# A change to a kernel

A Trainium2 kernel in raw Bass for eight cores. Each change is traced through the code before it is run; then its result is given, and at the end why.

## The inputs

From the reference program:

~~~python
kernel_name = 'mk_sandwich_d1_jaxref_1024_6fd208'
def setup_inputs(seed: int = 0):
    np.random.seed(seed)
    _w = jnp.asarray
    def _L0_attn_setup():
        import jax, jax.numpy as jnp
        import numpy as np
        _DENSE_LOCAL_W = 32
        _DYADIC = [48, 64, 96, 128, 192, 256, 384, 512, 768, 1024, 1536]
        OFFSETS = sorted(set(range(_DENSE_LOCAL_W + 1)) | set(_DYADIC))
        B, N, D, H = (2, 4096, 1024, 16)
        HD = D // H
        NEG = -1e+30
        def _shift(t, o):
            if o == 0:
                return t
            n = t.shape[2]
            return jnp.pad(t, ((0, 0), (0, 0), (o, 0), (0, 0)))[:, :, :n]
        key = jax.random.key(seed)
        ks = jax.random.split(key, 9)
        alphas = jnp.linspace(0.2, 2.0, H)
        delta = jnp.log1p(jnp.asarray(OFFSETS, dtype=jnp.float32))
        pos_bias = -delta[:, None] * alphas[None, :]
        return {'x': jax.random.normal(ks[0], (B, N, D), jnp.float32), 'qkv_w': jax.random.normal(ks[1], (3 * D, D), jnp.float32) * 0.02, 'qkv_b': jax.random.normal(ks[2], (3 * D,), jnp.float32) * 0.01, 'out_w': jax.random.normal(ks[3], (D, D), jnp.float32) * 0.02, 'out_b': jnp.zeros((D,), jnp.float32), 'gate_w': jax.random.normal(ks[4], (D, D), jnp.float32) * 0.02, 'gate_b': jnp.zeros((D,), jnp.float32), 'pos_bias': pos_bias, 'scale_embed': jax.random.normal(ks[5], (len(OFFSETS), HD), jnp.float32) * 0.02, 'if_gain': 1.0 + jax.random.normal(ks[6], (H,), jnp.float32) * 0.05}
    _L0_attn_in = _L0_attn_setup()
    def _L0_ffn_setup():
        import jax, jax.numpy as jnp
        import numpy as np
        OUT_FEATURES = 512
        IN_FEATURES = 512
        def _unfold_tt(G1, G2):
            W = jnp.einsum('abcd,cefg->abefdg', G1, G2)
            return W.reshape(OUT_FEATURES, IN_FEATURES)
        key = jax.random.key(seed)
        ks = jax.random.split(key, 5)
        std = np.sqrt(2.0 / IN_FEATURES).astype(np.float32)
        x = jax.random.normal(ks[0], (8, 4096, 2 * IN_FEATURES), dtype=jnp.float32)
        G1_R = jax.random.uniform(ks[1], (1, 32, 4, 32), jnp.float32, -std, std)
        G2_R = jax.random.uniform(ks[2], (4, 16, 1, 16), jnp.float32, -std, std)
        G1_I = jax.random.uniform(ks[3], (1, 32, 4, 32), jnp.float32, -std, std)
        G2_I = jax.random.uniform(ks[4], (4, 16, 1, 16), jnp.float32, -std, std)
        bias_real = jnp.zeros((OUT_FEATURES,), jnp.float32)
        bias_imag = jnp.zeros((OUT_FEATURES,), jnp.float32)
        return {'x': x, 'G1_R': G1_R, 'G2_R': G2_R, 'G1_I': G1_I, 'G2_I': G2_I, 'bias_real': bias_real, 'bias_imag': bias_imag}
    _L0_ffn_in = _L0_ffn_setup()
    _d = {
        "L0_attn_x": _L0_attn_in["x"],
        "L0_attn_qkv_w": _L0_attn_in["qkv_w"],
        "L0_attn_qkv_b": _L0_attn_in["qkv_b"],
        "L0_attn_out_w": _L0_attn_in["out_w"],
        "L0_attn_out_b": _L0_attn_in["out_b"],
        "L0_attn_gate_w": _L0_attn_in["gate_w"],
        "L0_attn_gate_b": _L0_attn_in["gate_b"],
        "L0_attn_pos_bias": _L0_attn_in["pos_bias"],
        "L0_attn_scale_embed": _L0_attn_in["scale_embed"],
        "L0_attn_if_gain": _L0_attn_in["if_gain"],
        "L0_ffn_G1_R": _L0_ffn_in["G1_R"],
        "L0_ffn_G2_R": _L0_ffn_in["G2_R"],
        "L0_ffn_G1_I": _L0_ffn_in["G1_I"],
        "L0_ffn_G2_I": _L0_ffn_in["G2_I"],
        "L0_ffn_bias_real": _L0_ffn_in["bias_real"],
        "L0_ffn_bias_imag": _L0_ffn_in["bias_imag"],
    }
    _x0 = _d["L0_attn_x"]
    _d["L0_attn_x"] = jax.random.normal(jax.random.fold_in(jax.random.key(seed), 1), (2, 8192, 1024), dtype=_x0.dtype)
    del _x0
    return _d
~~~

## The kernel

This version passes the check below. Parts that the changes do not touch are left out, as marked.

~~~python
import contextlib
from collections import defaultdict
import numpy as np
import concourse.bass as bass
import concourse.mybir as mybir
from concourse.bass_utils import run_bass_kernel_spmd
F32 = mybir.dt.float32
F16 = mybir.dt.float16
AF = mybir.ActivationFunctionType
ALU = mybir.AluOpType
AX = mybir.AxisListType
B, N, D, H, HD = 2, 8192, 1024, 16, 64
TOK, HALO, TOT = 2048, 1536, 3584
NG = TOT // 512
NQ = TOK // 128
NU = 16
DENSE = list(range(33))
DYAD = [48, 64, 96, 128, 192, 256, 384, 512, 768, 1024, 1536]
OIDX = {o: i for i, o in enumerate(DENSE + DYAD)}
SLOT_OFF = [32 - s for s in range(33)] + [48] + \
           [256, 192, 128, 64] + [1536, 1024, 512] + [384, 96] + [768]
NS = len(SLOT_OFF)
CGROUPS = [(34, 4, 40, 2), (38, 3, 0, 16), (41, 2, 36, 9), (43, 1, 24, 1)]
LRUN, CRUN = 49, 47
WK = 112
ROW = H * WK
SKEW = ROW + 16
PIMG = 128 * 29696
NEG = -30000.0
CC = 48 + 128 + NS
ENGINES = ("sync", "tensor", "vector", "scalar", "gpsimd")
class Queues:
    def __init__(self):
        self.q = {e: [] for e in ENGINES}
        self.count = defaultdict(int)
    def op(self, eng, fn, *waits, done=True):
        tok = None
        if done:
            self.count[eng] += 1
            tok = (eng, self.count[eng])
        self.q[eng].append((fn, waits, tok, 1))
        return tok
    def dma(self, eng, slot, out, in_, *waits):
        self.count[slot] += 16
        tok = (slot, self.count[slot])
        self.q[eng].append((lambda e: e.dma_start(out=out, in_=in_), waits, tok, 16))
        return tok
    def emit(self, nc, stack):
        sems = {s: stack.enter_context(nc.semaphore("s_" + s)) for s in self.count}
        with nc.Block() as block:
            for eng in ENGINES:
                def body(e, ops=self.q[eng]):
                    seen = {}
                    for fn, waits, tok, amount in ops:
                        for w in waits:
                            if w is not None and seen.get(w[0], 0) < w[1]:
                                e.wait_ge(sems[w[0]], w[1])
                                seen[w[0]] = w[1]
                        if fn is None:
                            continue
                        ins = fn(e)
                        if tok is not None:
                            ins.then_inc(sems[tok[0]], amount)
                on_engine(block, eng)(body)
def on_engine(block, eng):
    return {"sync": block.sync, "tensor": block.tensor, "vector": block.vector,
            "scalar": block.scalar, "gpsimd": block.gpsimd}[eng]
def sv(h, off, *dims, p0=0, np_=128):
    pitch = h.shape[1]
    return bass.AP(h, p0 * pitch + off, [[pitch, np_]] + [list(d) for d in dims])
def build_program():
    nc = bass.Bass("TRN2", target_bir_lowering=False)
    t = {}
    def din(name, shape, dtype=F32):
        t[name] = nc.dram_tensor(name, shape, dtype, kind="ExternalInput")
    def dint(name, shape, dtype=F16):
        t[name] = nc.dram_tensor(name, shape, dtype, kind="Internal")
# ... lines 78 to 86 left out
    t["out"] = nc.dram_tensor("out", [TOK, D], F32, kind="ExternalOutput")
# ... lines 88 to 95 left out
    op, dma = qs_.op, qs_.dma
    def sb(name, cols, dtype=F16):
        return es.enter_context(nc.sbuf_tensor(name, [128, cols], dtype))
    rk = sb("rk", 8 * TOT)
    rq = sb("rq", 8 * TOK)
    ry = sb("ry", 5 * 4096)
    rw0, rw1, rw2 = sb("rw0", 8192), sb("rw1", 8192), sb("rw2", 8192)
    rx = sb("rx", 3 * 1024, F32)
# ... lines 104 to 106 left out
    idb = sb("idb", 128)
# ... lines 108 to 113 left out
    ps = es.enter_context(nc.psum_tensor("ps", [128, 4096], F32))
    ph = ps.bitcast(F16)
    kbc, qbc, gbc, vbc, hifg = (cst[:, 8 * i:8 * i + 8] for i in range(5))
    epsc = stt_[:, 95:96]
    bank = [None] * 8
    cl = dma("scalar", "cl", cst[:], t["consts"].ap())
# ... lines 120 to 122 left out
    def constants():
        op("vector", lambda e: e.tensor_copy(idb[:], cst[:, 48:176]), cl)
        op("vector", lambda e: e.tensor_scalar(seb[:], cst[:, 176:176 + NS], 8.0, None, ALU.mult))
        op("vector", lambda e: e.tensor_scalar(qbc, qbc, 0.125, None, ALU.mult))
        op("vector", lambda e: e.tensor_scalar(gbc, gbc, 0.5, None, ALU.mult))
        return op("vector", lambda e: e.tensor_scalar(hifg, hifg, 0.5, None, ALU.mult))
    xtok, xfree = {}, {}
    XB = [rx[:, i * 1024:(i + 1) * 1024] for i in range(3)] + [rv.bitcast(F32)[:, 0:1024]]
    XB += [rw1.bitcast(F32)[:, i * 1024:(i + 1) * 1024] for i in range(4)]
    def xr(tt):
        return XB[tt] if tt < 8 else XB[tt % 4]
    def x_load(tt):
        if tt < NG * 4:
            i = tt if tt < 8 else tt % 4
            xtok[tt] = dma("sync", f"xa{i}", xr(tt),
                           bass.AP(t["xs"], tt * 128 * D, [[D, 128], [1, D]]), xfree.get(tt))
    wkt, wqt, gts = {}, {}, []
    for i in range(8):
        x_load(i)
    def w_load(dst, name, n, *waits):
        c = 8192 // n
        return {i: dma("gpsimd", f"{name}{i}", dst[:, i * c:(i + 1) * c], t[name].ap()[i], *waits) for i in range(n)}
    def w_part(dst, name, i, *waits):
        return dma("gpsimd", f"{name}{i}", dst[:, i * 2048:(i + 1) * 2048], t[name].ap()[i], *waits)
    rqf = rq.bitcast(F32)
    GOFF = [oc * 1024 + 256 for oc in (5, 4)]
# ... lines 149 to 151 left out
    wkt[3] = w_part(rw0, "wk", 3)
    def g_load(ri, *waits):
        gts.append((dma("gpsimd", f"ga{ri}", sv(rqf, GOFF[ri], [128, 4], [1, 128]),
                        bass.AP(t["g1"], ri * 4 * 128 * 128, [[128, 128], [128 * 128, 4], [1, 128]]), *waits),
                    dma("gpsimd", f"gb{ri}", sv(rqf, GOFF[ri] + 512, [1, 64]), t["g2"].ap()[ri])))
    for ri in range(2):
# ... lines 158 to 166 left out
    def zero_fill(tok):
        if zeros:
            name, o, n = zeros.pop(0)
            src = sv(zt, 0, [0, n // 1024], [1, 1024])
            zl[0] = dma("scalar", "zero", bass.AP(t[name], o, [[n, 128], [1, n]]), src, z0, tok)
    AOFF, TOFF = 7 * 1024 + 256, 6 * 1024 + 256
# ... lines 173 to 175 left out
    wst = {"tok": None, "free": [None, None], "n": 0}
# ... lines 177 to 201 left out
    ysl = [(rw2, 0), (rw2, 4096)] + [(ry, i * 4096) for i in range(5)]
    def stats(src0, src1, base, *waits):
        st = [stt_[:, base:base + 6], stt_[:, base + 6:base + 12]]
        op("vector", lambda e: e.bn_stats(st[0], src0), *waits, done=False)
        b1 = op("vector", lambda e: e.bn_stats(st[1], src1))
        a = op("vector", lambda e: e.bn_aggr(stt_[:, base + 12:base + 14], stt_[:, base:base + 12]), b1)
        return a
    def ln_1(tt):
        x = xr(tt)
        base = (tt % 2) * 16
        a = stats(x[:, 0:512], x[:, 512:1024], base, xtok[tt])
        return op("scalar", lambda e: e.activation(stt_[:, base + 14:base + 15], stt_[:, base + 13:base + 14],
                                                   AF.Sqrt, bias=epsc), a, y1t_tok.get(tt - 2))
# ... lines 215 to 236 left out
        dst = sv(yt, yo + (tt % 4) * 128, [512, 8], [1, 128])
        src = sv(ph, 3 * 1024, [128, 8], [1, 128])
# ... lines 239 to 244 left out
    def pj_bank():
        b = pjn[0] % pjbanks[0]
        pjn[0] += 1
        return b
    def fm_chunk(w, wt, g, oc, evict):
        b = pj_bank()
        yt, yo = ysl[g]
        for ic in range(8):
            wof = (oc // 2) * 2048 + ic * 256 + (oc % 2) * 128
            mm = op("tensor", lambda e, ic=ic, wof=wof: e.matmul(
                ps[:, b * 512:(b + 1) * 512], w[:, wof:wof + 128],
                yt[:, yo + ic * 512:yo + (ic + 1) * 512], start=(ic == 0), stop=(ic == 7)),
                wt[oc // 2], bank[b], *(y1tok[4 * g + j] for j in range(4)), done=(ic == 7))
        bank[b] = evict(ps[:, b * 512:(b + 1) * 512], mm)
        return mm
    def k_chunk(g, oc):
        def ev(src, mm):
            kev[g, oc] = op("scalar", lambda e: e.activation(
                rk[:, oc * TOT + g * 512:oc * TOT + (g + 1) * 512], src, AF.Identity, bias=kbc[:, oc:oc + 1]), mm, cc)
            return kev[g, oc]
        return fm_chunk(rw0, wkt, g, oc, ev)
    def q_chunk(g, oc):
        def ev(src, mm):
            qev[g, oc] = op("scalar", lambda e: e.activation(
                rq[:, oc * TOK + (g - 3) * 512:oc * TOK + (g - 2) * 512], src, AF.Identity,
                bias=qbc[:, oc:oc + 1], scale=0.125), mm, cc, *((wst["tok"], *wst["free"]) if g >= 4 else ()))
            return qev[g, oc]
        return fm_chunk(rw1, wqt, g, oc, ev)
    def v_chunk(tt, half, eng):
        g, s = tt // 4, tt % 2
        b = pj_bank()
        src = ps[:, b * 512:(b + 1) * 512]
# ... lines 277 to 282 left out
        dst = rv[:, s * 1024 + half * 512:s * 1024 + (half + 1) * 512]
        if eng == "scalar":
            bank[b] = op("scalar", lambda e: e.copy(dst, src), mm, vst[s])
        else:
            bank[b] = op("vector", lambda e: e.tensor_copy(dst, src), mm, vst[s])
        vtok[tt, half] = bank[b]
        if half == 1:
            vst[s] = dma("scalar", f"v{s}", bass.AP(t["vimg"], tt * 128 * D, [[D, 128], [1, D]]),
                         rv[:, s * 1024:(s + 1) * 1024], vtok[tt, 0], vtok[tt, 1])
            vdone[tt] = vst[s]
# ... lines 293 to 298 left out
    def qk_pair():
        b = 4 + 2 * (qkn[0] % 2)
        qkn[0] += 1
        return b
    def evict(eng, dst, src, *waits):
        if eng == "scalar":
            return op("scalar", lambda e: e.copy(dst, src), *waits)
        return op(eng, lambda e: e.tensor_copy(dst, src), *waits)
    def s_chunk(b, slot, c8, eng, mm):
        dst = sv(rs, slot * ROW + c8 * 8, [16, WK], [2, 4], [1, 2])
        src = sv(ps, b * 512, [1, WK], [WK, 4], [512, 2])
        bank[b] = bank[b + 1] = evict(eng, dst, src, mm, rsfree[slot])
        return bank[b]
    def local_chunk(qt, c8, eng):
        slot = (rsn[0] // 2) % 2
        rsn[0] += 1
# ... lines 315 to 317 left out
        for hpl in range(4):
            hp = 4 * c8 + hpl
            for hb in range(2):
                for r in range(2):
                    mm = op("tensor", lambda e, hp=hp, hpl=hpl, hb=hb, r=r: e.matmul(
                        ps[hb * 64:(hb + 1) * 64, (b + r) * 512 + hpl * WK:(b + r) * 512 + (hpl + 1) * WK],
                        rq[r * 64:(r + 1) * 64, hp * TOK + n0 + hb * 64:hp * TOK + n0 + hb * 64 + 64],
                        rk[r * 64:(r + 1) * 64, hp * TOT + HALO + n0 + hb * 64 - 48:
                           hp * TOT + HALO + n0 + hb * 64 + 64],
                        start=True, stop=True, tile_position=(r * 64, hb * 64)),
                        bank[b], bank[b + 1], kev[g, hp], qev[g, hp], done=(hpl == 3 and hb == 1 and r == 1))
        rstok[c8] = s_chunk(b, slot, c8, eng, mm)
        if c8 == 1:
            for hb in range(2):
                rsfree[slot] = dma("sync", f"s{slot}",
                                   bass.AP(t["simg"], (qt * 128 + hb * 64) * SKEW, [[ROW, 64], [1, ROW]]),
                                   rs[hb * 64:(hb + 1) * 64, slot * ROW:(slot + 1) * ROW], rstok[0], rstok[1])
            sdone[qt] = rsfree[slot]
    sq = {}
# ... lines 337 to 351 left out
    for n, (chunk, g, oc) in enumerate(work):
        tt = 4 + n // 2
# ... lines 354 to 360 left out
        mm = chunk(g, oc)
        if n % 4 == 3:
# ... lines 363 to 365 left out
            if 1 <= k < 5:
                wqt[k - 1] = w_part(rw1, "wq", k - 1, mm, y1t_tok[3 + k])
            if k >= 3:
                zero_fill(mm)
        if chunk is k_chunk:
            lastk = mm
        elif oc == 7:
# ... lines 373 to 375 left out
    lastq = mm
    assert not zeros
    vst[0] = vst[1] = y1t_tok[NG * 4 - 1]
    wvt.update(w_load(rw0, "wv", 2, lastk))
    wgt = {}
    LB = [rw1[:, i * 784:(i + 1) * 784] for i in range(2)]
    CB = [rw1[:, 1568 + i * 752:1568 + (i + 1) * 752] for i in range(2)]
    PM = [rw1[:, 3072 + i * 704:3072 + (i + 1) * 704] for i in range(2)]
    PP = [rw1[:, 4480 + i * 704:4480 + (i + 1) * 704] for i in range(2)]
    QS = [rw1[:, 5888 + i * 704:5888 + (i + 1) * 704] for i in range(3)] + \
         [rt[:, i * 704:(i + 1) * 704] for i in range(2)] + [rx.bitcast(F16)[:, 4864:4864 + 704]]
    TB = [rx[:, i * 704:(i + 1) * 704] for i in range(2)]
    TH = [rx[:, 2048 + i * 512:2048 + (i + 1) * 512] for i in range(2)]
    NQS = len(QS)
    qsfree = [lastq] * NQS
    qstok = {}
    s1done, pdone, scat = {}, {}, {}
    gath = {}
    def coarse_qk(u, c8):
# ... lines 395 to 397 left out
        for hpl in range(4):
            hp = 4 * c8 + hpl
            for k in range(2):
                for r in range(2):
                    mm = op("tensor", lambda e, hp=hp, hpl=hpl, k=k, r=r: e.matmul(
                        ps[k * 64:(k + 1) * 64, (b + r) * 512 + hpl * WK:(b + r) * 512 + (hpl + 1) * WK],
                        sv(rq, hp * TOK + 2 * u + k, [32, 64], p0=r * 64, np_=64),
                        sv(rk, hp * TOT + 2 * u + k, [32, WK], p0=r * 64, np_=64),
                        start=True, stop=True, tile_position=(r * 64, k * 64)),
                        bank[b], bank[b + 1], kev[6, 7], qev[6, 7], done=(hpl == 3 and k == 1 and r == 1))
        rstok[c8] = s_chunk(b, slot, c8, "scalar", mm)
        if c8 == 1:
            rsfree[slot] = dma("scalar", f"s{slot}", bass.AP(t["cimg"], u * 128 * ROW, [[ROW, 128], [1, ROW]]),
                               rs[:, slot * ROW:(slot + 1) * ROW], rstok[0], rstok[1])
            cdone[u] = rsfree[slot]
        return mm
    def coarse_qs(u):
        b = qk_pair()
        for hp in range(8):
            for k in range(2):
                for r in range(2):
                    mm = op("tensor", lambda e, hp=hp, k=k, r=r: e.matmul(
                        ps[k * 64:(k + 1) * 64, (b + r) * 512 + hp * NS:(b + r) * 512 + (hp + 1) * NS],
                        sv(rq, hp * TOK + 2 * u + k, [32, 64], p0=r * 64, np_=64),
                        seb[r * 64:(r + 1) * 64, :], start=True, stop=True, tile_position=(r * 64, k * 64)),
                        bank[b], bank[b + 1], cc, done=(hp == 7 and k == 1 and r == 1))
        s = u % NQS
        dst = sv(QS[s].tensor, QS[s].offset, [NS, 2], [2 * NS, 8], [1, NS])
        src = sv(ps, b * 512, [512, 2], [NS, 8], [1, NS])
        bank[b] = bank[b + 1] = qstok[u] = evict("scalar", dst, src, mm, qsfree[s])
        return mm
    def gather(v):
        s = v % 2
        for k in range(2):
            gl = dma("gpsimd", f"gl{s}",
                     sv(rw1, s * 784, [1, 16 * LRUN], p0=k * 64, np_=64),
                     bass.AP(t["simg"], (2 * v + k) * SKEW, [[32 * SKEW, 64], [1, 16 * LRUN]]),
                     *(sdone[q] for q in range(NQ)), s1done.get(v - 2), lastq)
        for k in range(2):
            gc = dma("gpsimd", f"gc{s}",
                     sv(rw1, 1568 + s * 752, [1, 16 * CRUN], p0=k * 64, np_=64),
                     bass.AP(t["cimg"], (2 * v + k) * 64 * ROW, [[SKEW, 64], [1, 16 * CRUN]]),
                     cdone[v], s1done.get(v - 2))
        gp = dma("gpsimd", f"gp{s}", PM[s], t["pbm"].ap()[v], s1done.get(v - 2), lastq)
        gath[v] = (gl, gc, gp)
    mxd, Zd, rzd = (smx[:, 16 * i:16 * i + 16] for i in range(3))
    expt = {}
    def softmax_a(v):
        s = v % 2
        L, C, T, Q = LB[s], CB[s], TB[s], QS[v % NQS]
        T3 = T.rearrange("p (h s) -> p h s", h=16)
        gl, gc, gp = gath[v]
        def logits(slot0, n, src, first):
            o_ = sv(rx, T.offset + slot0, [NS, 16], [1, n])
            q_ = sv(Q.tensor, Q.offset + slot0, [NS, 16], [1, n])
            return op("vector", lambda e: e.scalar_tensor_tensor(o_, q_, 1.0, src, ALU.add, ALU.mult),
                      *first)
        w = (gl, gc, qstok[v], pdone.get(v - 2))
        logits(0, 33, sv(rw1, L.offset + 16 * 16, [1, 16], [16, 33]), w)
        logits(33, 1, sv(rw1, L.offset, [1, 16], [16, 1]), ())
        for s0, n, p0, st in CGROUPS:
            a = logits(s0, n, sv(rw1, C.offset + p0 * 16, [1, 16], [st * 16, n]), ())
        qsfree[v % NQS] = a
        s1done[v] = op("vector", lambda e: e.tensor_tensor(T, T, PM[s], ALU.add), a, gp)
        m = op("vector", lambda e: e.tensor_reduce(mxd, T3, AX.X, ALU.max), s1done[v])
        mb = sv(smx, 0, [1, 16], [0, NS])
        d = op("vector", lambda e: e.tensor_tensor(T3, T3, mb, ALU.subtract), m)
        expt[v] = op("scalar", lambda e: e.activation(T, T, AF.Exp), d)
    def softmax_b(v):
        P_, T = PP[v % 2], TB[v % 2]
        T3 = T.rearrange("p (h s) -> p h s", h=16)
        z = op("vector", lambda e: e.tensor_reduce(Zd, T3, AX.X, ALU.add), expt[v])
        rz = op("vector", lambda e: e.reciprocal(rzd, Zd), z)
        po = P_.rearrange("p (s h) -> p s h", h=16)
        ti = sv(rx, T.offset, [1, NS], [NS, 16])
        rb = sv(smx, 32, [0, NS], [1, 16])
        pdone[v] = op("vector", lambda e: e.tensor_tensor(po, ti, rb, ALU.mult), rz, scat.get(v - 2))
    def scatter(v):
        P_ = PP[v % 2]
        sem = f"sc{v % 2}"
        for k in range(2):
            c = 2 * v + k
            dma("sync", sem, bass.AP(t["plimg"], c * SKEW + 256, [[32 * SKEW, 64], [1, 528]]),
                P_[k * 64:(k + 1) * 64, 0:528], pdone[v], zl[0])
            dma("sync", sem, bass.AP(t["plimg"], c * SKEW, [[32 * SKEW, 64], [1, 16]]),
                P_[k * 64:(k + 1) * 64, 528:544])
        for s0, n, p0, st in CGROUPS:
            scat[v] = dma("sync", sem,
                          bass.AP(t["pcimg"], v * 128 * SKEW + p0 * 16, [[SKEW, 128], [st * 16, n], [1, 16]]),
                          P_[:, s0 * 16:(s0 + n) * 16].rearrange("p (s h) -> p s h", h=16))
    CF = 0
    PR = [16384 + i * ROW for i in range(2)]
    PH = 16384 + 2 * ROW
    VB = [16384 + 3 * ROW + i * 2048 for i in range(3)]
    PT = [rv, rs]
    prfree, vbfree, ptfree, phfree = [()] * 2, [None] * 3, [None] * 2, [None] * 2
    raw, vld, pcp, ptt = {}, {}, {}, {}
    def raw_load(U, *waits):
        s, kind, idx = U % 2, "cl"[U // NU], U % NU
        img = t["plimg"] if kind == "l" else t["pcimg"]
        for half in range(2):
            raw[U] = dma("sync", f"bp{s}", sv(rk, PR[s], [1, ROW], p0=half * 64, np_=64),
                         bass.AP(img, (idx * 128 + half * 64) * SKEW, [[ROW, 64], [1, ROW]]), *prfree[s], *waits)
    def v_load(U):
        s, kind, idx = U % 3, "cl"[U // NU], U % NU
        for half in range(2):
            if kind == "l":
                src = bass.AP(t["vimg"], (HALO + idx * 128 + half * 64 - 48) * D, [[D, WK], [1, D]])
            else:
                src = bass.AP(t["vimg"], (2 * idx + half) * D, [[32 * D, WK], [1, D]])
            vld[U] = dma("sync", f"bv{s}", sv(rk, VB[s] + half * 1024, [1, 1024], np_=WK), src, vbfree[s],
                         *(vdone[tt] for tt in range(NG * 4)))
    def p_sort(U, hh, eng):
        dst = sv(rk, PH + hh * 8 * WK, [WK, 8], [1, WK])
        src = sv(rk, PR[U % 2] + hh * 8, [1, 8], [16, WK])
        pcp[U, hh] = evict(eng, dst, src, raw[U], phfree[hh])
        if hh == 1:
            prfree[U % 2] = (pcp[U, 0], pcp[U, 1])
    def p_turn(U, hh, b, eng):
        for h in range(8):
            tp = op("tensor", lambda e, h=h: e.transpose(
                bass.AP(ph, b * 1024 + h * 128, [[8192, WK], [1, 128]]),
                sv(rk, PH + (hh * 8 + h) * WK, [1, WK]), idb[:]), pcp[U, hh], bank[b], done=(h == 7))
        phfree[hh] = tp
        bank[b] = ptt[U, hh] = evict(eng, PT[U % 2][0:WK, hh * 1024:(hh + 1) * 1024],
                                     bass.AP(ph, b * 1024, [[8192, WK], [1, 1024]]), tp, ptfree[U % 2])
    def pv_unit(U, b):
        s = U % 3
        for half in range(2):
            for hp in range(8):
                for r in range(2):
                    h = 2 * hp + r
                    mm = op("tensor", lambda e, h=h, hp=hp, r=r, half=half: e.matmul(
                        ps[r * 64:(r + 1) * 64, b * 512 + hp * 128 + half * 64:b * 512 + hp * 128 + half * 64 + 64],
                        sv(rk, VB[s] + half * 1024 + h * 64, [1, 64], np_=WK),
                        PT[U % 2][0:WK, h * 128 + half * 64:h * 128 + half * 64 + 64],
                        start=True, stop=True, tile_position=(0, r * 64)),
                        ptt[U, 0], ptt[U, 1], vld[U], bank[b], bank[b + 1], done=(hp == 7 and r == 1))
        vbfree[s] = ptfree[U % 2] = mm
        return mm
    def class_turn(U):
        b = qk_pair()
        p_turn(U, 0, b, "scalar")
        p_turn(U, 1, b + 1, "scalar")
    def class_sort(U):
        p_sort(U, 0, "vector")
        p_sort(U, 1, "vector")
    cpart = {}
    def class_pv(u):
        b = qk_pair()
        mm = pv_unit(u, b)
        src = sv(ps, b * 512, [128, 8], [1, 128])
        dst = sv(rk, CF + u * 128, [TOK, 8], [1, 128])
        bv = sv(cst, 24, [1, 8], [0, 128])
        cpart[u] = bank[b] = bank[b + 1] = op(
            "vector", lambda e: e.tensor_tensor(dst, src, bv, ALU.add), mm, lastqk)
    gslot = {3: 0, 4: 1, 5: 2, 6: 3}
    gtok, thfree, gn = {}, [None, None], [0]
    def g_chunk(g, oc):
        s = gn[0] % 2
        gn[0] += 1
        def ev(src, mm):
            th = op("scalar", lambda e: e.activation(TH[s], src, AF.Tanh, bias=gbc[:, oc:oc + 1], scale=0.5),
                    mm, thfree[s])
            dst = ry[:, gslot[g] * 4096 + oc * 512:gslot[g] * 4096 + (oc + 1) * 512]
            gtok[g, oc] = thfree[s] = op("gpsimd", lambda e: e.tensor_scalar(
                dst, TH[s], hifg[:, oc:oc + 1], hifg[:, oc:oc + 1], ALU.mult, ALU.add), th, gfree[g])
            return th
        return fm_chunk(rw2, wgt, g, oc, ev)
    XS = [rqf[:, 4096 + i * 1024:4096 + (i + 1) * 1024] for i in range(4)]
    obr, fbr = rt[:, 0:1024], rt[:, 1024:2048]
    brt = []
    def bias_rows():
        hi = rs[0:2, 2048:3072]
        z = op("gpsimd", lambda e: e.memset(rt[:], 0.0), rsfree[0], rsfree[1], qsfree[3], qsfree[4])
        a = op("gpsimd", lambda e: e.memset(sel[:], 0.0))
        a = op("gpsimd", lambda e: e.memset(sel[0:2, :], 1.0), a)
        for i, (nm, dst) in enumerate((("ob2", obr), ("fb2", fbr))):
            b = XS[i][0:2, :]
            ld = dma("gpsimd", f"br{i}", b, t[nm].ap(), lastqk)
            a = op("gpsimd", lambda e, b=b: e.tensor_copy(hi, b), ld, a)
            a = op("gpsimd", lambda e, b=b, d_=dst[0:2, :]: e.tensor_tensor(d_, b, hi, ALU.subtract), a, z)
            a = op("gpsimd", lambda e, d_=dst[0:1, :]: e.tensor_copy(d_, hi[0:1, :]), a)
        brt.append(a)
    gfree = {}
    lastqk = None
    wbl = wol = None
    gwork = [(g, oc) for g in range(3, NG) for oc in range(8)]
    def g_next(n):
        for _ in range(n):
            if gwork:
                g, oc = gwork.pop(0)
                mm = g_chunk(g, oc)
                if oc == 7:
                    gfree[g + 1] = mm
    wbig, wo_ = rw0, rq
    vwork = [(tt, half) for tt in range(NG * 4) for half in range(2)]
    bank_v, y01free = [None], []
    def v_next(n):
        for _ in range(n):
            if vwork:
                tt, half = vwork.pop(0)
                mm = v_chunk(tt, half, "scalar")
                if (tt, half) == (7, 1):
                    y01free.append(mm)
                if (tt, half) == (11, 1):
                    gfree[3] = mm
                bank_v[0] = mm
    while qk:
        local_chunk(*qk.pop(0), "vector")
        v_next(1)
    NB = 35
    for s in range(NB):
        if s < 16:
            coarse_qk(s, 0)
            v_next(1)
            coarse_qk(s, 1)
            v_next(1)
        if s < 16:
            if s >= 2:
                softmax_a(s - 2)
            lastqk = coarse_qs(s)
            if s >= 2:
                v_next(1)
            if s in (4, 6, 8, 10):
                wgt[s // 2 - 2] = w_part(rw2, "wg", s // 2 - 2, *y01free)
        elif s < 19:
            if s == 16:
                v_next(len(vwork))
                prfree[0] = prfree[1] = (lastqk,)
                vbfree[0] = vbfree[1] = vbfree[2] = lastqk
                phfree[0] = phfree[1] = lastqk
                thfree[0] = thfree[1] = qsfree[5]
                ptfree[0], ptfree[1] = vst[0], rsfree[0]
                for u in range(2):
                    raw_load(u, scat[u])
                for u in range(3):
                    v_load(u)
            g_next(2)
            if s < 18:
                softmax_a(s - 2)
            softmax_b(s - 3)
            scatter(s - 3)
            g_next(2 if s < 18 else 1)
            for i in range((s - 16) * 3, min((s - 15) * 3, 8)):
                wol = dma("gpsimd", "wol", wo_[:, i * 1024:(i + 1) * 1024],
                          bass.AP(t["wo"], i * 1024, [[8192, 128], [1, 1024]]), lastqk)
        else:
            w = s - 19
            if w == 0:
                op("scalar", None, vst[0], vst[1], rsfree[0], rsfree[1], done=False)
                op("vector", None, vst[0], vst[1], rsfree[0], rsfree[1], done=False)
                class_sort(0)
                raw_load(2, scat[2])
                class_turn(0)
                class_sort(1)
            U = w + 3
            raw_load(U, *((scat[U],) if U < NU else (scat[v] for v in range(NU))))
            if w < 13:
                g_next(1)
            class_turn(w + 1)
            class_sort(w + 2)
            class_pv(w)
            v_load(U)
            if w in (12, 13):
                wbl = dma("gpsimd", "wbl", wbig[:, (w - 12) * 4096:(w - 11) * 4096],
                          bass.AP(t["wbimg"], (w - 12) * 4096, [[8192, 128], [1, 4096]]),
                          bank_v[0], wst["free"][0], wst["free"][1])
        if s + 1 - 2 in range(NU):
            gather(s - 1)
        if s < 16 and s - 3 in range(NU):
            softmax_b(s - 3)
            scatter(s - 3)
        if s == 24:
            bias_rows()
    smlast = pdone[NU - 1]
    FO = [rx[:, i * 1024:(i + 1) * 1024] for i in range(2)]
    AT = [rw1[:, i * 1024:(i + 1) * 1024] for i in range(2)]
    GA = [rw1[:, (2 + i) * 1024:(3 + i) * 1024] for i in range(2)]
    X2 = [rw1[:, (4 + i) * 1024:(5 + i) * 1024] for i in range(2)]
    XT = [rw1[:, (6 + i) * 1024:(7 + i) * 1024] for i in range(2)]
    xsl, xsfree = {}, [brt[0]] * 4
    odone = []
    pvm, gat, opm, x1t, c1t, x2t, x2f, ffm, aggt, xtt = ({} for _ in range(10))
    def sc(i, n=1):
        return stt_[:, i:i + n]
    def x_again(tt):
        if tt < NQ:
            xsl[tt] = dma("sync", f"xs{tt % 4}", XS[tt % 4],
                          bass.AP(t["xs"], (HALO + tt * 128) * D, [[D, 128], [1, D]]), xsfree[tt % 4])
    opb, ffb = {}, {}
    pjn[0], pjbanks[0] = 0, 4
    def d_pv(tt):
        pvm[tt] = pv_unit(NU + tt, 5)
    def d_merge(tt):
        src = sv(ps, 5 * 512, [128, 8], [32, 4], [1, 32])
        cin = sv(rk, CF + 4 * tt, [TOK, 8], [1, 4], [64, 32])
        at = AT[tt % 2].rearrange("p (a i c) -> p a i c", a=8, i=4)
        bank[5] = bank[6] = mrg[tt] = op("vector", lambda e: e.tensor_tensor(at, src, cin, ALU.add),
                                         pvm[tt], cpart[NU - 1], smlast)
    def d_gate(tt):
        g = 3 + tt // 4
        gsrc = sv(ry, gslot[g] * 4096 + (tt % 4) * 128, [512, 8], [1, 128])
        a2 = AT[tt % 2].rearrange("p (a n) -> p a n", a=8)
        go = GA[tt % 2].rearrange("p (a n) -> p a n", a=8)
        gat[tt] = op("vector", lambda e: e.tensor_tensor(go, a2, gsrc, ALU.mult), mrg[tt], gtok[g, 7], opm.get(tt - 2))
    def proj(src, w, wrow, half, *waits):
        b = pj_bank()
        dst = ps[:, b * 512:(b + 1) * 512]
        op("tensor", lambda e: e.matmul(dst, sel[:], wrow[:, half * 512:(half + 1) * 512], start=True, stop=False),
           bank[b], brt[0], *waits, done=False)
        for ic in range(8):
            mm = op("tensor", lambda e, ic=ic: e.matmul(
                dst, src[:, ic * 128:(ic + 1) * 128], w[:, ic * 1024 + half * 512:ic * 1024 + (half + 1) * 512],
                start=False, stop=(ic == 7)), done=(ic == 7))
        return b, mm
    def d_op(tt, half):
        opb[tt, half], opm[tt] = proj(GA[tt % 2], wo_, obr, half, gat[tt], wol)
    def d_ln(tt):
        X = XS[tt % 4]
        src = [ps[:, opb[tt, h] * 512:(opb[tt, h] + 1) * 512] for h in range(2)]
# ... lines 719 to 721 left out
        r = op("vector", lambda e: e.reciprocal(sc(14), sc(14)), q)
        c1 = sc(80 + tt % 4)
        for h in range(2):
            x1t[tt] = bank[opb[tt, h]] = op("vector", lambda e, h=h: e.scalar_tensor_tensor(
                Xh[h], src[h], sc(14), Xh[h], ALU.mult, ALU.add), r, xsl[tt])
        op("vector", lambda e: e.tensor_tensor(c1, sc(12), sc(14), ALU.mult), done=False)
        a = stats(Xh[0], Xh[1], 16, x1t[tt])
        q = op("scalar", lambda e: e.activation(sc(30), sc(29), AF.Sqrt, bias=epsc), a)
        r = op("vector", lambda e: e.reciprocal(sc(30), sc(30)), q)
        m = op("vector", lambda e: e.tensor_scalar(sc(31), sc(28), sc(30), -1.0, ALU.mult, ALU.mult), r)
        x2t[tt] = op("scalar", lambda e: e.activation(X2[tt % 2], X, AF.Identity, bias=sc(31), scale=sc(30)),
                     m, x2f.get(tt - 2))
    def d_tr(tt):
        for c in range(8):
            tp = op("tensor", lambda e, c=c: e.transpose(ph[:, 7 * 1024 + c * 128:7 * 1024 + (c + 1) * 128],
                                                         X2[tt % 2][:, c * 128:(c + 1) * 128], idb[:]),
                    x2t[tt], bank[7], done=(c == 7))
        x2f[tt] = tp
        bank[7] = xtt[tt] = op("scalar", lambda e: e.copy(XT[tt % 2], ph[:, 7168:8192]), tp, ffm.get(tt - 2))
    def d_ffn(tt):
        for half in range(2):
            ffb[tt, half], ffm[tt] = proj(XT[tt % 2], wbig, fbr, half, xtt[tt], wbl)
    def ff_src(tt):
        return [ps[:, ffb[tt, h] * 512:(ffb[tt, h] + 1) * 512] for h in range(2)]
    def d_fin1(tt):
        src = ff_src(tt)
        a = stats(src[0], src[1], 32, ffm[tt])
        aggt[tt] = op("scalar", lambda e: e.activation(sc(46), sc(45), AF.Sqrt, bias=epsc), a)
    def d_fin2(tt):
        r = op("vector", lambda e: e.reciprocal(sc(46), sc(46)), aggt[tt])
        m = op("vector", lambda e: e.scalar_tensor_tensor(
            sc(47), sc(44), sc(46), sc(80 + tt % 4), ALU.mult, ALU.add), r)
        m = op("vector", lambda e: e.tensor_scalar(sc(47), sc(47), -1.0, None, ALU.mult), m)
        fom[tt] = m
    def d_fo(tt):
        src, m = ff_src(tt), fom[tt]
        for h in range(2):
            fo = FO[tt % 2][:, h * 512:(h + 1) * 512]
            fot[tt] = bank[ffb[tt, h]] = op(
                "scalar", lambda e, fo=fo, h=h: e.activation(fo, src[h], AF.Identity, bias=sc(47), scale=sc(46)),
                m, fofree[tt % 2])
    fofree, fot, mrg, fom = [pdone[NU - 1]] * 2, {}, {}, {}
    def d_out(tt):
        X = XS[tt % 4]
        a = op("gpsimd" if tt < NQ - 2 else "vector",
               lambda e: e.tensor_tensor(X, X, FO[tt % 2], ALU.add), fot[tt], x2t[tt])
        fofree[tt % 2] = a
        xsfree[tt % 4] = dma("sync", f"o{tt % 4}", bass.AP(t["out"], tt * 128 * D, [[D, 128], [1, D]]), X, a)
        odone.append(xsfree[tt % 4])
    bank[3] = trfree[0]
    for tt in range(4):
        x_again(tt)
    for s in range(NQ + 4):
        old, tr, pj = (s - 3 if 0 <= s - 3 < NQ else None, s - 2 if 0 <= s - 2 < NQ else None,
                       s - 1 if 0 <= s - 1 < NQ else None)
        if s + 3 < NQ:
            raw_load(NU + s + 3)
        if s + 1 < NQ:
            p_turn(NU + s + 1, 0, 4, "scalar")
        if s + 2 < NQ:
            p_sort(NU + s + 2, 0, "gpsimd")
        if old is not None:
            d_fin1(old)
        if s < NQ:
            d_pv(s)
            if s + 3 < NQ:
                v_load(NU + s + 3)
            d_merge(s)
        if old is not None:
            d_fin2(old)
        if s < NQ:
            d_gate(s)
        if pj is not None:
            d_op(pj, 0)
        if tr is not None:
            d_tr(tr)
        if s + 1 < NQ:
            p_turn(NU + s + 1, 1, 4, "scalar")
        if s + 2 < NQ:
            p_sort(NU + s + 2, 1, "gpsimd")
        if old is not None:
            d_fo(old)
        if pj is not None:
            d_op(pj, 1)
        if pj is not None:
            d_ln(pj)
        g_next(3)
        if tr is not None:
            d_ffn(tr)
        if old is not None:
            d_out(old)
        if s >= 3:
            x_again(s + 1)
    op("sync", None, *odone[-4:], done=False)
    with nc.allow_non_contiguous_dma(reason="skewed rows"):
        qs_.emit(nc, es)
    es.close()
    return nc
def _g1(g1):
    g1 = np.asarray(g1, np.float32).reshape(32, 4, 32)
    p = np.arange(128)
    out = np.empty((4, 128, 4, 32), np.float32)
    for c in range(4):
        for ic in range(4):
            out[ic, :, c, :] = g1[:, c, ic * 8 + p // 16].T
    return out.reshape(4, 128, 128)
def _g2(g2):
    g2 = np.asarray(g2, np.float32).reshape(4, 16, 16)
    p = np.arange(128)
    out = np.empty((128, 4, 16), np.float32)
    for c in range(4):
        out[:, c, :] = g2[c, :, p % 16]
    return out.reshape(128, 64)
def _wchunks(wT, n):
    w = wT.reshape(8, 128, n, 1024 // n)
    return np.ascontiguousarray(w.transpose(2, 1, 0, 3).reshape(n, 128, 8192 // n))
def _cols(v):
    return np.ascontiguousarray(np.asarray(v, np.float32).reshape(8, 128).T)
def _build_inputs(ins):
# ... lines 841 to 865 left out
    )
    tok = (32 * np.arange(64)[None, None, :] + 2 * np.arange(NU)[:, None, None]
           + np.arange(2)[None, :, None]).reshape(NU, 128)
    in_maps = []
    for core in range(8):
# ... lines 871 to 873 left out
        src = x[b, max(s0 - HALO, 0): s0 + TOK]
        xs[TOT - src.shape[0]:] = src
        pbm = np.empty((NU, 128, H, NS), np.float32)
        for s, o in enumerate(SLOT_OFF):
            ok = (s0 + tok) >= o
            pbm[:, :, :, s] = np.where(ok[:, :, None], pb[OIDX[o]][None, None, :], NEG)
        in_maps.append(dict(common, xs=xs, pbm=pbm.reshape(NU, 128, H * NS).astype(np.float16)))
    return in_maps
_prog_cache = {}
def kernel(**inputs):
    in_maps = _build_inputs(inputs)
    if "nc" not in _prog_cache:
        _prog_cache["nc"] = build_program()
    nc = _prog_cache["nc"]
    res = run_bass_kernel_spmd(nc, in_maps, core_ids=list(range(8)))
    out = np.empty((B, N, D), np.float32)
    for core in range(8):
        b, qq = core // 4, core % 4
        out[b, qq * TOK:(qq + 1) * TOK] = res.results[core]["out"]
    return out
~~~

## The check

Each version is built for the chip and then run in the instruction-level simulator with its race detector on. The run must end, and the outputs must be finite and agree with the reference within bounds. A version can fail by a data race, a semaphore race, a deadlock, NaN or inf, wrong values, a read of memory that it has not written, or a refusal by the build. The simulator fills memory that was never written with NaN and refuses most reads of bytes that still belong to an earlier tile.

## Change 1, to the kernel above

~~~diff
--- before.py
+++ after.py
@@ -486,54 +486,71 @@
                           bass.AP(t["pcimg"], v * 128 * SKEW + p0 * 16, [[SKEW, 128], [st * 16, n], [1, 16]]),
                           P_[:, s0 * 16:(s0 + n) * 16].rearrange("p (s h) -> p s h", h=16))
     CF = 0
-    PR = [16384 + i * ROW for i in range(2)]
-    PH = 16384 + 2 * ROW
-    VB = [16384 + 3 * ROW + i * 2048 for i in range(3)]
+    RB = [(rq, 14592), (rq, 8192), (rq, 9984), (rk, 16384), (rk, 16384 + ROW)]
+    PHB = [(rk, 16384 + 2 * ROW), (rq, 12800)]
+    VB = [(rk, 16384 + 3 * ROW + i * 2048) for i in range(3)] + [(rw1, i * 2048) for i in range(3)]
     PT = [rv, rs]
-    prfree, vbfree, ptfree, phfree = [()] * 2, [None] * 3, [None] * 2, [None] * 2
+    prfree, vbfree, ptfree, phfree = [()] * 5, [()] * 6, [None] * 2, {}
     raw, vld, pcp, ptt = {}, {}, {}, {}
+    def r_of(U):
+        return U % 5 if U < NU else 3 + U % 2
+    def ph_of(U):
+        return U % 2 if U < NU else 0
+    def v_of(U):
+        return U % 6 if U < NU else (U - NU) % 3
+    zr = [None]
+    def raw_zero():
+        for h, o in RB:
+            for p0 in range(0, 128, 32):
+                zr[0] = op("vector", lambda e, h=h, o=o, p0=p0: e.memset(
+                    sv(h, o + (0 if p0 % 64 else 1280), [1, 512], p0=p0, np_=32), 0.0), lastqk)
     def raw_load(U, *waits):
-        s, kind, idx = U % 2, "cl"[U // NU], U % NU
+        s, kind, idx = r_of(U), "cl"[U // NU], U % NU
         img = t["plimg"] if kind == "l" else t["pcimg"]
-        for half in range(2):
-            raw[U] = dma("sync", f"bp{s}", sv(rk, PR[s], [1, ROW], p0=half * 64, np_=64),
-                         bass.AP(img, (idx * 128 + half * 64) * SKEW, [[ROW, 64], [1, ROW]]), *prfree[s], *waits)
+        for p0 in range(0, 128, 32):
+            k0 = 512 if p0 % 64 else 0
+            raw[U] = dma("sync", f"bp{s}", sv(RB[s][0], RB[s][1] + k0, [1, 1280], p0=p0, np_=32),
+                         bass.AP(img, (idx * 128 + p0 // 64 * 64) * SKEW + p0 % 64 * ROW + k0, [[ROW, 32], [1, 1280]]),
+                         *prfree[s], *waits)
     def v_load(U):
-        s, kind, idx = U % 3, "cl"[U // NU], U % NU
+        s, kind, idx = v_of(U), "cl"[U // NU], U % NU
         for half in range(2):
             if kind == "l":
                 src = bass.AP(t["vimg"], (HALO + idx * 128 + half * 64 - 48) * D, [[D, WK], [1, D]])
             else:
                 src = bass.AP(t["vimg"], (2 * idx + half) * D, [[32 * D, WK], [1, D]])
-            vld[U] = dma("sync", f"bv{s}", sv(rk, VB[s] + half * 1024, [1, 1024], np_=WK), src, vbfree[s],
+            vld[U] = dma("sync", f"bv{s}", sv(VB[s][0], VB[s][1] + half * 1024, [1, 1024], np_=WK), src, *vbfree[s],
                          *(vdone[tt] for tt in range(NG * 4)))
     def p_sort(U, hh, eng):
-        dst = sv(rk, PH + hh * 8 * WK, [WK, 8], [1, WK])
-        src = sv(rk, PR[U % 2] + hh * 8, [1, 8], [16, WK])
-        pcp[U, hh] = evict(eng, dst, src, raw[U], phfree[hh])
+        (h, o), (hr, o_r), r = PHB[ph_of(U)], RB[r_of(U)], r_of(U)
+        dst = sv(h, o + hh * 8 * WK, [WK, 8], [1, WK])
+        src = sv(hr, o_r + hh * 8, [1, 8], [16, WK])
+        pcp[U, hh] = evict(eng, dst, src, raw[U], zr[0], phfree.get((ph_of(U), hh), lastqk))
         if hh == 1:
-            prfree[U % 2] = (pcp[U, 0], pcp[U, 1])
+            prfree[r] = (pcp[U, 0], pcp[U, 1])
     def p_turn(U, hh, b, eng):
+        hd, o = PHB[ph_of(U)]
         for h in range(8):
             tp = op("tensor", lambda e, h=h: e.transpose(
                 bass.AP(ph, b * 1024 + h * 128, [[8192, WK], [1, 128]]),
-                sv(rk, PH + (hh * 8 + h) * WK, [1, WK]), idb[:]), pcp[U, hh], bank[b], done=(h == 7))
-        phfree[hh] = tp
+                sv(hd, o + (hh * 8 + h) * WK, [1, WK]), idb[:]), pcp[U, hh], bank[b], done=(h == 7))
+        phfree[ph_of(U), hh] = tp
         bank[b] = ptt[U, hh] = evict(eng, PT[U % 2][0:WK, hh * 1024:(hh + 1) * 1024],
                                      bass.AP(ph, b * 1024, [[8192, WK], [1, 1024]]), tp, ptfree[U % 2])
     def pv_unit(U, b):
-        s = U % 3
+        s = v_of(U)
+        vh, vo = VB[s]
         for half in range(2):
             for hp in range(8):
                 for r in range(2):
                     h = 2 * hp + r
                     mm = op("tensor", lambda e, h=h, hp=hp, r=r, half=half: e.matmul(
                         ps[r * 64:(r + 1) * 64, b * 512 + hp * 128 + half * 64:b * 512 + hp * 128 + half * 64 + 64],
-                        sv(rk, VB[s] + half * 1024 + h * 64, [1, 64], np_=WK),
+                        sv(vh, vo + half * 1024 + h * 64, [1, 64], np_=WK),
                         PT[U % 2][0:WK, h * 128 + half * 64:h * 128 + half * 64 + 64],
                         start=True, stop=True, tile_position=(0, r * 64)),
                         ptt[U, 0], ptt[U, 1], vld[U], bank[b], bank[b + 1], done=(hp == 7 and r == 1))
-        vbfree[s] = ptfree[U % 2] = mm
+        vbfree[s], ptfree[U % 2] = (mm,), mm
         return mm
     def class_turn(U):
         b = qk_pair()
@@ -573,8 +590,8 @@
         a = op("gpsimd", lambda e: e.memset(sel[:], 0.0))
         a = op("gpsimd", lambda e: e.memset(sel[0:2, :], 1.0), a)
         for i, (nm, dst) in enumerate((("ob2", obr), ("fb2", fbr))):
-            b = XS[i][0:2, :]
-            ld = dma("gpsimd", f"br{i}", b, t[nm].ap(), lastqk)
+            b = (rx[0:2, 0:1024], rw1.bitcast(F32)[0:2, 3072:4096])[i]
+            ld = dma("gpsimd", f"br{i}", b, t[nm].ap(), pdone[NU - 1])
             a = op("gpsimd", lambda e, b=b: e.tensor_copy(hi, b), ld, a)
             a = op("gpsimd", lambda e, b=b, d_=dst[0:2, :]: e.tensor_tensor(d_, b, hi, ALU.subtract), a, z)
             a = op("gpsimd", lambda e, d_=dst[0:1, :]: e.tensor_copy(d_, hi[0:1, :]), a)
@@ -624,15 +641,15 @@
         elif s < 19:
             if s == 16:
                 v_next(len(vwork))
-                prfree[0] = prfree[1] = (lastqk,)
-                vbfree[0] = vbfree[1] = vbfree[2] = lastqk
-                phfree[0] = phfree[1] = lastqk
+                prfree = [(lastqk,)] * 5
+                vbfree[0:3] = [(lastqk,)] * 3
+                raw_zero()
                 thfree[0] = thfree[1] = qsfree[5]
                 ptfree[0], ptfree[1] = vst[0], rsfree[0]
-                for u in range(2):
+                for u in range(5):
                     raw_load(u, scat[u])
-                for u in range(3):
-                    v_load(u)
+                    if u < 3:
+                        v_load(u)
             g_next(2)
             if s < 18:
                 softmax_a(s - 2)
@@ -642,27 +659,33 @@
             for i in range((s - 16) * 3, min((s - 15) * 3, 8)):
                 wol = dma("gpsimd", "wol", wo_[:, i * 1024:(i + 1) * 1024],
                           bass.AP(t["wo"], i * 1024, [[8192, 128], [1, 1024]]), lastqk)
+            if s == 18:
+                for i in range(2):
+                    wbl = dma("gpsimd", "wbl", wbig[:, i * 4096:(i + 1) * 4096],
+                              bass.AP(t["wbimg"], i * 4096, [[8192, 128], [1, 4096]]),
+                              bank_v[0], wst["free"][0], wst["free"][1])
         else:
             w = s - 19
             if w == 0:
                 op("scalar", None, vst[0], vst[1], rsfree[0], rsfree[1], done=False)
                 op("vector", None, vst[0], vst[1], rsfree[0], rsfree[1], done=False)
                 class_sort(0)
-                raw_load(2, scat[2])
                 class_turn(0)
                 class_sort(1)
-            U = w + 3
-            raw_load(U, *((scat[U],) if U < NU else (scat[v] for v in range(NU))))
+                vbfree[3:6] = [(scat[NU - 2], scat[NU - 1], pdone[NU - 1])] * 3
+                for u in range(3, 6):
+                    v_load(u)
+            U = {12: 16, 13: 17, 15: 18}.get(w, w + 5 if w < 11 else None)
+            if U is not None:
+                raw_load(U, *((scat[U],) if U < NU else (scat[v] for v in range(NU))))
             if w < 13:
                 g_next(1)
             class_turn(w + 1)
             class_sort(w + 2)
             class_pv(w)
-            v_load(U)
-            if w in (12, 13):
-                wbl = dma("gpsimd", "wbl", wbig[:, (w - 12) * 4096:(w - 11) * 4096],
-                          bass.AP(t["wbimg"], (w - 12) * 4096, [[8192, 128], [1, 4096]]),
-                          bank_v[0], wst["free"][0], wst["free"][1])
+            U = {12: 16, 13: 17, 14: 18}.get(w, w + 6 if w < 10 else None)
+            if U is not None:
+                v_load(U)
         if s + 1 - 2 in range(NU):
             gather(s - 1)
         if s < 16 and s - 3 in range(NU):
@@ -676,7 +699,7 @@
     GA = [rw1[:, (2 + i) * 1024:(3 + i) * 1024] for i in range(2)]
     X2 = [rw1[:, (4 + i) * 1024:(5 + i) * 1024] for i in range(2)]
     XT = [rw1[:, (6 + i) * 1024:(7 + i) * 1024] for i in range(2)]
-    xsl, xsfree = {}, [brt[0]] * 4
+    xsl, xsfree = {}, [pcp[12, 1]] * 2 + [phfree[1, 1]] * 2
     odone = []
     pvm, gat, opm, x1t, c1t, x2t, x2f, ffm, aggt, xtt = ({} for _ in range(10))
     def sc(i, n=1):
@@ -737,7 +760,7 @@
                                                          X2[tt % 2][:, c * 128:(c + 1) * 128], idb[:]),
                     x2t[tt], bank[7], done=(c == 7))
         x2f[tt] = tp
-        bank[7] = xtt[tt] = op("scalar", lambda e: e.copy(XT[tt % 2], ph[:, 7168:8192]), tp, ffm.get(tt - 2))
+        bank[7] = xtt[tt] = op("scalar", lambda e: e.copy(XT[tt % 2], ph[:, 7168:8192]), tp, brt[0], ffm.get(tt - 2))
     def d_ffn(tt):
         for half in range(2):
             ffb[tt, half], ffm[tt] = proj(XT[tt % 2], wbig, fbr, half, xtt[tt], wbl)
@@ -760,7 +783,7 @@
             fot[tt] = bank[ffb[tt, h]] = op(
                 "scalar", lambda e, fo=fo, h=h: e.activation(fo, src[h], AF.Identity, bias=sc(47), scale=sc(46)),
                 m, fofree[tt % 2])
-    fofree, fot, mrg, fom = [pdone[NU - 1]] * 2, {}, {}, {}
+    fofree, fot, mrg, fom = [brt[0]] * 2, {}, {}, {}
     def d_out(tt):
         X = XS[tt % 4]
         a = op("gpsimd" if tt < NQ - 2 else "vector",
~~~

### Trace

1. The diff in order.
 - `RB` gives five raw slots: rq at 14592, 8192, 9984 and rk at 16384, 18176. `PHB` gives two sort buffers (rk 19968, rq 12800). `VB` gives six V buffers, three in rk and three in rw1 0..6144.
 - `prfree`, `vbfree` and `phfree` change shape. `raw_zero` adds 20 vector memsets.
 - `raw_load` becomes four DMAs of 32 rows by 1280 columns on `bp0`..`bp4`. `v_load` uses `bv0`..`bv5`. `p_sort`, `p_turn` and `pv_unit` are re-indexed.
 - `bias_rows` stages in rx 0..1024 and rw1 (F16) 6144..8192, behind `pdone[NU - 1]`.
 - s == 16 issues five raw loads and the zeroing, s == 18 the `wbl` loads, and the w loop has a new prefetch schedule.
 - `xsfree`, the `XT` copy and `fofree` get new waits.

2. Extents. rq has 16384 columns. RB0 is 14592..16384, RB1 8192..9984, RB2 9984..11776, and PHB1 12800..14592. These are disjoint, and above `wo_` (0..8192). rk has 28672 columns, and its slots end at 21760 + 6144 = 27904. CF ends at 16384. rw1's new V slots end at 6144. Nothing leaves its tensor.

3. Do the shortened loads keep all nonzero data? Row i of a 64-row block, read at stride ROW from an image of stride SKEW = ROW + 16, holds its run at 16i..16i+784 (local) or 16i+752 (coarse). For i = 31 the end is 1280; for i = 32 the start is 512, and for i = 63 the end is 1792. Rows with `p0 % 64 == 0` load 0..1280, the others 512..1792. The source offset `(idx*128 + p0//64*64)*SKEW + p0%64*ROW + k0` is the old address of that row plus k0. The dropped columns lie in zero gaps of the image.

4. Is every column written before `p_sort` reads it? The memset covers 1280..1792 for p0 = 0, 64 and 0..512 for p0 = 32, 96. That is exactly the complement, and it does not overlap the loads. `p_sort` waits `raw[U]` and `zr[0]`, the last memset; vector is FIFO. Later loads never touch the zero strips. Starts at 0/32/64/96 with 32 partitions are quadrants, and a 2-byte memset into SBUF is ordinary.

5. Who last used the bytes the first loads and memsets overwrite? rq and rk serve q and k matmuls; the last is `coarse_qs(15)`, which sets `lastqk`. The memsets, `prfree = [(lastqk,)] * 5` and `vbfree[0:3]` all wait for it. MATMULs complete in program order, so one token covers the earlier ones. `prfree` is rebound in the scope that owns it, so the nested functions see the new list.

6. Raw slots by hand.
 - s = 16 loads U = 0..4 with `scat[0..4]`; scatter has reached 12 by s = 15, so those tokens exist.
 - w = 0: `class_sort(0)` sets `prfree[0]`, then `raw_load(5)` takes slot 0.
 - w = 1: U = 6, slot 1, freed by sort(1) at w = 0.
 - w = 10: U = 15, slot 0, freed by sort(10).
 - w = 12: U = 16, slot 3, last sorted for 13 at w = 11.
 - w = 13: U = 17, slot 4, sort(14) at w = 12.
 - w = 15: U = 18, slot 3, sort(16) at w = 14.
 - The final loop starts with 19 in slot 4, sort(17) at w = 15.
 Every unit is loaded before it is sorted. All earlier increments of a `bp` semaphore were awaited by the freeing sort, so a total of 64 more per load is unambiguous.

7. Sort buffers. U = 0 uses PHB0 and U = 1 PHB1, each behind the default `lastqk`. Even U reuses key (0,hh) after the turn two units before. U = 16 (w = 14) follows turn(14) at w = 13; U = 17 (w = 15) follows turn(16) called just before. In the final loop `p_turn(17,0)` precedes `p_sort(18,0)`. No token is stale.

8. V buffers. 0..2 are loaded at s = 16, 3..5 at w = 0. `v_load(w+6)` follows `class_pv(w)` in the same slot through U = 15 at w = 9. U = 16, 17, 18 take slots 0, 1, 2 after pv 12, 13, 14 in the same trips; 19 takes slot 0 after `d_pv(0)`. All waits name tokens already made.

9. Are the rw1 bytes free at w = 0? LB, CB and PM are last read by softmax_a(15), before `pdone[15]` on vector. PP is read by the scatter DMAs, and `scat[14]`, `scat[15]` are full totals for both semaphores. V slot 5 also covers 5888..6144 of QS[0], last read for v = 12, before `pdone[15]`. The three waits in `vbfree[3:6]` cover all of it.

10. Could the merge phase overwrite V data still being read? pv(15) reads slot 3, rw1 0..2048, which is also AT. `d_merge` waits `pvm[tt]`, a later matmul. GA follows `mrg`, X2 follows the projection chain, and XT begins at 6144, outside V.

11. Bias staging. rx 0..1024 was TB, and rw1 6144..8000 was QS; both are finished at `pdone[15]`, made at s = 18, while `bias_rows` is called at s = 24. The gpsimd ops chain through `a`, ending in `brt[0]`. FO is behind `fofree = [brt[0]]*2`, and XT behind the added `brt[0]`. TH begins at rx 2048. `hi` stays in rs above PT's 2048 columns.

12. Can x_again hit raw or sort data? XS0 and XS1 (8192..12288) hold RB1 and RB2, last read for U = 11 and 12, hence `pcp[12, 1]`. XS2 and XS3 hold PHB1 and RB0. The last user is U = 15: `phfree[1, 1]` is its second turn, which waits `pcp[15, 1]`, so RB0's reads are done too. `bias_rows` no longer writes XS.

13. `wbl` at s = 18 writes rw0. v_chunk's matmul lines are left out, but `bank_v[0]` is the last token after `v_next(len(vwork))` at s = 16, and the waits are those used before. `wbl` is a total of two DMAs; `d_ffn` waits for that total.

14. Deadlock? On sync the five raw loads and three V loads precede scatter(13). They wait only on `scat[0..4]`, `lastqk` and `vdone`, none needing scatter(13). V loads 3..5 come after scatter(15). At w = 0, `raw_load(5)` waits on sort(0), which needs only `raw[0]` and `zr[0]`. The vector memsets wait on a matmul whose evictions are already queued. No cycle appears.

15. Forecast. Every new reuse closes on a token made earlier. The riskiest is V data in rw1 over live softmax buffers, closed by `vbfree[3:6] = [(scat[NU - 2], scat[NU - 1], pdone[NU - 1])] * 3`; next is the x reload over rq, closed by `pcp[12, 1]` and `phfree[1, 1]`. The left-out bodies leave small doubt. A pass is expected.

Verdict before the run: it passes the check (chance of passing: 90 in 100).

### Result

The version passed the check. It also gave the right result on a Trainium2 chip.

## Why change 1 passed

A near version failed with a data race:

~~~text
RaceCondition: Serialization hazard (Pool instruction with Q7 core 0 writing SBUF partitions 32-47 then Pool instruction with Q7 core 2 writing SBUF partitions 32-47): the earlier instruction is Pool instruction #200 and engine Pool is only synchronized with Pool instructions through #100 when the current instruction issues; two Q7 cores both reading, or both writing, the same 16 SBUF partitions at the same time can corrupt data and hang the Pool engine (seen on trn2 hardware). Make the Pool engine wait for the earlier instruction's completion before it issues the current one.
Earlier instruction:
[cut]
~~~

From that version to this one:

~~~diff
--- before.py
+++ after.py
@@ -503,5 +503,5 @@
         for h, o in RB:
             for p0 in range(0, 128, 32):
-                zr[0] = op("gpsimd", lambda e, h=h, o=o, p0=p0: e.memset(
+                zr[0] = op("vector", lambda e, h=h, o=o, p0=p0: e.memset(
                     sv(h, o + (0 if p0 % 64 else 1280), [1, 512], p0=p0, np_=32), 0.0), lastqk)
     def raw_load(U, *waits):
~~~

The easiest break is the zeroing of the slot columns that the shortened loads skip. `raw_load` fills 0..1280 or 512..1792 of each 1792-column slot. `raw_zero` fills the other 512, and `p_sort` waits on `zr[0]`. The memsets start at partitions 0, 32, 64 and 96, so the engine that runs them matters.

Here they are `op("vector", ...)`, so no Q7 core takes part. In the near version the same line was `op("gpsimd", ...)`. Cores are then counted from the operand's start, so a memset at `p0=32` has core 0 writing partitions 32-47. The message pairs that with a later Pool instruction whose core 2 writes 32-47, as one starting at partition 0 does. The memsets do not form that pair among themselves, because each spans only 32 partitions, two cores' worth. The later instruction is likely the `tensor_scalar` in `g_chunk`, issued by the following `g_next(2)`. It waits on `th` and `gfree[g]`, not on `zr[0]`. It writes `ry`, so the bytes differ, but the message's rule concerns the same 16 partitions. The rule comes from the message and the settled core count. The Trainium skill's GPSIMD Engine Reference says that consecutive Pool instructions are no barrier between cores, but it does not state this rule.

Other reuses hold through `lastqk`, `prfree`, `phfree`, `vbfree`, `xsfree`, `pdone[NU - 1]`, `bank_v[0]` and `brt[0]`.

The trace in hindsight. The forecast was right. Step 4 decided it for the strips: ranges, `zr[0]` and the vector engine. It never asked what the engine choice prevents, which is what the near version shows.

False words:
- Step 4, "Later loads never touch the zero strips": later raw loads do not, but `x_again` overwrites the strips in rq, since XS covers 8192..16384. Step 12 covers that reuse.
- Step 14, sort(0) "needs only `raw[0]` and `zr[0]`": it also waits on `lastqk`, the default of `phfree.get`.

Neither changes the outcome. Step 13 leaned on `v_chunk`, partly left out. The simulator run settles that step's order and step 14's absence of a deadlock; the chip run gave the right result.

To carry over. When a change adds memsets on partition sub-ranges, check which engine runs them: on Pool, cores count from the operand's start, so a write that starts at 32 beside a Pool instruction that writes all 128 partitions needs a completion wait or an explicit drain between the two, even where the bytes differ.
